# A change to a kernel

A Trainium2 kernel in raw Bass. Each change is traced through the code before it is run; then its result is given, and at the end why.

## The inputs

From the reference program:

~~~python
kernel_name = 'mk_adj_ffn_d2_adj_r2_4f2064'
~~~

The reference program's inputs, by name, type and shape:

~~~text
x: float32 [2048, 512]
adj: float32 [2048, 2048]
L0_gnn_W_seq: float32 [512, 512]
L0_gnn_a1: float32 [32]
L0_gnn_a2: float32 [32]
L0_gnn_W_out: float32 [512, 512]
L0_gnn_b_out: float32 [512]
L0_ffn_gate_w: float32 [512, 8]
L0_ffn_w_gate: float32 [8, 512, 384]
L0_ffn_w_up: float32 [8, 512, 384]
L0_ffn_w_down: float32 [8, 384, 512]
L1_ffn_Wr: float32 [512, 8]
L1_ffn_br: float32 [8]
L1_ffn_W1: float32 [8, 512, 2048]
L1_ffn_b1: float32 [8, 2048]
L1_ffn_W2: float32 [8, 2048, 512]
L1_ffn_b2: float32 [8, 512]
~~~

## The kernel

This version passes the check below. Parts that the changes do not touch are left out, as marked.

~~~python
import math
from contextlib import ExitStack
import concourse.bass as bass
from concourse import mybir
F32 = mybir.dt.float32
F32R = mybir.dt.float32r
BF16 = mybir.dt.bfloat16
FP8 = mybir.dt.float8e4
U32 = mybir.dt.uint32
I32 = mybir.dt.int32
ALU = mybir.AluOpType
ACT = mybir.ActivationFunctionType
AX = mybir.AxisListType
RMAX = bass.bass_isa.ReduceOp.max
P = 128
N = 2048
D = 512
NT = N // P
KD = D // P
H = 16
DH = D // H
C1 = DH + 1
# ... lines 23 to 31 left out
WC = D + 2 * H
# ... lines 33 to 39 left out
START = 3
# ... lines 41 to 57 left out
    def __init__(self, eng, sem, passed=None):
        self.eng, self.sem, self.n, self.off, self.passed = eng, sem, 0, 0, passed
    def link(self, ins):
        self.n += 1
        ins.then_inc(self.sem, 1)
        self.hold()
# ... lines 64 to 83 left out
    def sem(self, name):
        s = self.nc.alloc_semaphore(f"{self.tag}_{name}")
        SPENT.append(s)
        return s
# ... lines 88 to 143 left out
def front(nc, k, adj, x, W_seq, a1, a2, seq, rowsum, isolated, mean, rstd, bn, adj8, mask, s1_row, vals, s1, s2,
          ea, eb, g, ns2, big_s2, s1_rows, adjT_dram, rows_in, spilled, done):
    HC = D // 2 + H
# ... lines 147 to 149 left out
    with ExitStack() as st:
# ... lines 151 to 153 left out
        a_spare, prod, s1T, xn = spare[:, 0:N], spare[:, N:2 * N], spare[0:H, 2 * N:3 * N], spare[:, 3 * N:3 * N + 2 * D]
        iso8 = spare[:, 3 * N + 2 * D:3 * N + 3 * D].bitcast(FP8)
        flat = vals[:].rearrange("p u t w s c -> p (u t w s c)")
        w = flat[:, 0:2 * KD * HC].rearrange("p (k f n) -> p k f n", k=KD, f=2)
        ab = flat[:, 3 * NT * 2 * C1:3 * NT * 2 * C1 + N].bitcast(BF16).rearrange("p (u n) -> p u n", u=2)
        a_rows = spare[:, 3 * N + 3 * D:3 * N + 3 * D + 2 * DH].rearrange("p (m d) -> p m d", m=2)
        ones_h = spare[0:H, 3 * N + 3 * D + 2 * DH:3 * N + 3 * D + 2 * DH + P]
# ... lines 161 to 166 left out
        dif, pos = (prod[:, n * NT * H:(n + 1) * NT * H].rearrange("p (t h) -> p t h", h=H) for n in (1, 2))
        top, high_row = c.sb("top", [P, H]), c.sb("high_row", [H, 1])
        diag_h = c.sb("diag_h", [H, H])
# ... lines 170 to 177 left out
        varied, rooted, normed, x_turned, high, low = (
            c.sem(n) for n in ("varied", "rooted", "normed", "x_turned", "high", "low"))
# ... lines 180 to 213 left out
        def sync(sp):
# ... lines 215 to 218 left out
            def load_x(q):
                sp.dma_start(seq[:, 4 * q:4 * q + 4].rearrange("p t h c -> p t (h c)")[:, :, 0:D],
# ... lines 221 to 224 left out
            sp.dma_start(a_rows[:, 0, :], a1.rearrange("(a d) -> a d", a=1).to_broadcast([P, DH])).then_inc(a_in, 16)
            sp.dma_start(a_rows[:, 1, :], a2.rearrange("(a d) -> a d", a=1).to_broadcast([P, DH])).then_inc(a_in, 16)
# ... lines 227 to 240 left out
            for u in range(2):
                sp.wait_ge(cast, NT - 2 + u)
                sp.dma_start(s1_row[:, u, :], s1_rows[u:u + 1, :].to_broadcast([P, N])).then_inc(rows_in[u], 16)
# ... lines 244 to 248 left out
        def gpsimd(pool):
# ... lines 250 to 254 left out
            ch.link(pool.tensor_tensor(wide, w[:, :, 1, 0:D // 2].rearrange("p k (h d) -> p k h d", d=DH),
                                       a_rows[:, 1:2, :].rearrange("p (a b) d -> p a b d", a=1).to_broadcast([P, KD, H // 2, DH]), ALU.mult))
# ... lines 257 to 261 left out
            ch.link(pool.tensor_tensor(w[:, :, 1, D // 2 + H // 2:HC], wide[:, :, :, 0], wide[:, :, :, 1], ALU.add))
            pool.sem_inc(wa_done, 1)
            pool.wait_ge(copied, 2 * NT)
            pool.memset(seq[:, :, :, DH:C1], 1.0).then_inc(pool_ready, 1)
# ... lines 266 to 268 left out
            prepare(Chain(pool, ch_p), seq, ea, eb, vals, 0, 0)
        def scalar(act):
# ... lines 271 to 284 left out
            def high_part(p):
# ... lines 286 to 288 left out
                act.copy(hi[p % 2][:], xT[p % 2][:]).then_inc(high, 1)
            def keep(p):
                for f in range(2):
                    act.wait_ge(summed, 2 * p + f + 1)
                    act.copy((s1, s2)[f][:, p, :], out[f][:, D // 2:HC]).then_inc(scored, 1)
                    act.copy(seq[:, p, 8 * f:8 * f + 8, 0:DH], out[f][:, 0:D // 2].rearrange("p (h d) -> p h d", d=DH)
# ... lines 295 to 306 left out
            for n, (what, i) in enumerate(ORDER):
# ... lines 308 to 320 left out
                elif what == "T":
                    misc_wait(act, (what, i))
                    act.copy(s1T[:, 512 * i:512 * i + 512], misc[0:H, :]).then_inc(row_kept, 1)
                elif (what, i) == ("M", 1):
                    act.wait_ge(difs, 1)
                    act.activation(ea[:], dif, ACT.Exp).then_inc(exps, 1)
                    act.activation(eb[:], dif, ACT.Exp, scale=SLOPE).then_inc(exps, 1)
# ... lines 328 to 333 left out
        def vector(dve):
            ch = Chain(dve, ch_v)
            def variances(q):
                tiles = slice(4 * q, 4 * q + 4)
                dve.wait_ge(x_in[q], 16)
                for n in members(tiles):
                    dve.bn_stats(bn[:, n, :], seq[:, n].rearrange("p h c -> p (h c)")[:, 0:D]).then_inc(ch_v, 1)
# ... lines 341 to 354 left out
            def norm(p):
                if p >= 2:
                    dve.wait_ge(x_turned, p - 1)
                dve.tensor_scalar(xn[:, (p % 2) * D:(p % 2 + 1) * D], seq[:, p].rearrange("p h c -> p (h c)")[:, 0:D],
                                  mean[:, p:p + 1], rstd[:, p:p + 1], ALU.subtract, ALU.mult).then_inc(normed, 1)
            def low_part(p):
                dve.wait_ge(high, p + 1)
                dve.tensor_tensor(lo[p % 2][:], xT[p % 2][:], hi[p % 2][:], ALU.subtract).then_inc(low, 1)
            def isolate(q):
# ... lines 364 to 367 left out
                dve.tensor_tensor(diag, k.identb[:].rearrange("p (a n) -> p a n", a=1).to_broadcast([P, 4, P]),
                                  isolated[:, 4 * q:4 * q + 4].rearrange("p (t a) -> p t a", a=1).to_broadcast([P, 4, P]),
# ... lines 370 to 375 left out
            def fill(q):
# ... lines 377 to 380 left out
                dve.tensor_tensor(adj8[:].bitcast(I32)[:, :, words], raw[:].bitcast(I32)[:, :, words],
                                  iso8.bitcast(I32)[:, words].rearrange("p (a n) -> p a n", a=1).to_broadcast([P, NT, P]),
# ... lines 383 to 386 left out
            for m, f in ((0, 0), (0, 1), (1, 0)):
                ch.link(dve.tensor_tensor(half, w[:, :, f, 0:D // 2].rearrange("p k (h d) -> p k h d", d=DH),
                                          a_rows[:, m:m + 1, :].rearrange("p (a b) d -> p a b d", a=1).to_broadcast([P, KD, H // 2, DH]), ALU.mult))
                ch.link(dve.tensor_reduce(w[:, :, m, D // 2 + f * H // 2:D // 2 + (f + 1) * H // 2], half, AX.X, ALU.add))
# ... lines 391 to 396 left out
            dve.tensor_tensor(w_lo[:], w, w_hi[:], ALU.subtract).then_inc(w_split, 1)
            evacuate(0)
            low_part(0)
            for what, i in ORDER[1:]:
# ... lines 401 to 421 left out
                elif (what, i) == ("M", 0):
                    misc_wait(dve, (what, i))
                    dve.tensor_reduce(high_row[:], misc[0:H, 0:P], AX.X, ALU.max).then_inc(maxed, 1)
                    dve.wait_ge(maxed, 1)
                    dve.tensor_scalar(diag_h[:], k.ident[0:H, 0:H], high_row[:], None, ALU.mult).then_inc(diag_h_ready, 1)
                elif (what, i) == ("M", 1):
                    misc_wait(dve, (what, i))
                    mrow = misc[:, 0:H].rearrange("p (a h) -> p a h", a=1).to_broadcast([P, NT, H])
                    dve.tensor_tensor(dif, s2[:], mrow, ALU.subtract).then_inc(difs, 1)
# ... lines 431 to 434 left out
        def tensor(pe):
# ... lines 436 to 449 left out
                        pe.wait_ge(scored, 2 * p + f - 1)
                    three_pass(pe, out[f][:], [(hi[p % 2][:, j, :], lo[p % 2][:, j, :], w_hi[:, j, f, :], w_lo[:, j, f, :])
                                               for j in range(KD)]).then_inc(summed, 1)
            def adjacency(t):
                pe.wait_ge(cast, t + 1)
                for f in range(2):
                    if t:
                        until_evacuated(pe, t - 1, f)
                    for j in range(NT // 2):
                        mm = pe.transpose(turned_ps[f][:, j, :], ab[:, t % 2, (8 * f + j) * P:(8 * f + j + 1) * P], k.identb[:])
                    mm.then_inc(turned, 1)
            for n, (what, i) in enumerate(ORDER):
                if what in "TIM":
                    misc_free(pe, MISC.index((what, i)))
                if what == "A":
                    adjacency(i)
                elif what == "P":
                    if i == 0:
                        turn(0)
                        pe.wait_ge(w_split, 1)
                    project(i)
                elif what == "T":
                    pe.wait_ge(scored, 8 * i + 7)
                    for q in range(4):
                        mm = pe.transpose(misc[0:H, q * P:(q + 1) * P], s1[:, 4 * i + q, :], k.ident[:])
                    mm.then_inc(misc_set, 1)
                elif what == "I":
                    pe.wait_ge(diag_ready, i + 1)
                    pe.matmul(misc[:], k.ones[:], diag.rearrange("p t n -> p (t n)"), start=True, stop=True).then_inc(misc_set, 1)
                elif i == 0:
                    pe.wait_ge(topped, 1)
                    pe.transpose(misc[0:H, 0:P], top[:], k.ident[:]).then_inc(misc_set, 1)
                else:
                    pe.wait_ge(diag_h_ready, 1)
                    pe.wait_ge(pool_ready, 1)
                    pe.matmul(misc[:, 0:H], ones_h, diag_h[:], start=True, stop=True).then_inc(misc_set, 1)
        return sync, gpsimd, scalar, vector, tensor
def prepare(ch, seq, ea, eb, vals, h, b):
    high = upper(vals)
    for w, e in ((0, ea), (1, eb)):
        ch.eng.tensor_tensor(vals[:, b, :, w, 0, :], seq[:, :, bass.ds(h, 1), :].rearrange("p t h c -> p t (h c)"),
                             e[:, :, bass.ds(h, 1)].to_broadcast([P, NT, C1]), ALU.mult).then_inc(ch.sem, 1)
    ch.n += 2
    ch.hold()
    for s in range(2):
        ch.link(ch.eng.tensor_tensor(vals[:, b, :, :, s + 1, :], vals[:, b, :, :, s, :], high[:, b, :, :, s, :], ALU.subtract))
def upper(vals):
    return vals[:].bitcast(BF16).rearrange("p u t w s (c z) -> p u t w s c z", z=2)[:, :, :, :, :, :, 1]
def attention(nc, k, adj8, mask, s1_row, vals, seq, ea, eb, g, ns2, big_s2, s1_rows, tables, tags, totals, rows_in, spilled, done,
              x, x_next, x_in, W_out, w_next, w_in, colhalf):
    HB = NT // 2
    HW = N // 2
    NQ = NT // 4
    COMPARED = [(2, 5, 7, 10, 13, 15)] + [(7, 11, 15)] * (H - 1)
    SPLIT = ((1, 2, 3), (1, 3))
    FLIPS = sum(len(quads) for quads in SPLIT)
    def compares(h, last):
        return sum(len(at) for at in COMPARED[:h]) + sum(j <= last for j in COMPARED[h])
    def steps(h, last):
        return NT * h + last + 1 - compares(h, last)
    def masks_made(h, j):
        return j + 1 if h == 0 else NT + NQ * (h - 1) + j // 4 + 1
    def flips(h, half, q):
        return FLIPS * h + half * len(SPLIT[0]) + SPLIT[half].index(q) + 1
    def until_used(eng, h, j):
        if h >= 2 and j < NT - 1:
            eng.wait_ge(mask_used, (h - 2) * (NT - 1) + j + 1)
        elif h >= 2:
            eng.wait_ge(half_done, START + 2 * (h - 1))
        elif h == 1:
            eng.wait_ge(spilled[j // 4], 16)
    with ExitStack() as st:
        c = Ctx(nc, st, "attn")
        below = [c.sb(f"below{half}", [P, len(quads), 4, HW], FP8) for half, quads in enumerate(SPLIT)]
        high = upper(vals)
        sums = c.sb("sums", [P, HB, 2 * C1])
        num, inv = c.sb("num", [P, HB, C1]), c.sb("inv", [P, 2, HB, 1])
        acc = [c.ps(f"acc{u}", [P, HB, 256]) for u in range(2)]
        stepped, compared, masked, flipped = c.sem("stepped"), c.sem("compared"), c.sem("masked"), c.sem("flipped")
        mask_used, half_done, acc_free = c.sem("mask_used"), c.sem("half_done"), c.sem("acc_free")
# ... lines 530 to 536 stand in the diff
                    n = table.shape[0] // P
                    first, last = n * (h - 2) // (H - 4), n * (h - 1) // (H - 4)
                    sp.dma_start(table[first * P:last * P, :].rearrange("(b p) d -> p b d", p=P),
                                 k.zeros[:, 0:table.shape[1]].rearrange("p (a d) -> p a d", a=1).to_broadcast([P, last - first, table.shape[1]])
                                 ).then_inc(cleared, 16)
            for h in range(2, H):
                sp.wait_ge(stepped, steps(h - 2, NT - 1))
                sp.wait_ge(compared, compares(h - 2, NT - 1))
                sp.dma_start(s1_row[:, h % 2, :], s1_rows[h:h + 1, :].to_broadcast([P, N])).then_inc(rows_in[h % 2], 16)
                if h < H - 2:
                    clear(h)
            sp.dma_start(tags.rearrange("(b p) c -> p b c", p=P),
                         k.no_token[:].rearrange("p (a c) -> p a c", a=1).to_broadcast([P, tags.shape[0] // P, 2])
                         ).then_inc(cleared, 16)
            for sums_of in totals:
                sp.dma_start(sums_of[N:N + P, :], k.zeros[:, 0:D]).then_inc(cleared, 16)
            sp.wait_ge(half_done, START + 2 * (H - 1))
            sp.dma_start(w_next, W_out.rearrange("(k p) n -> p k n", p=P)).then_inc(w_in, 16)
            for q in range(4):
                sp.dma_start(x_next[:, 4 * q:4 * q + 4, :],
                             x[512 * q:512 * q + 512, :].rearrange("(t p) d -> p t d", p=P)).then_inc(x_in, 16)
            sp.wait_ge(cleared, 16 * len(tables) * (H - 4) + 16 + 16 * len(totals))
        def scalar(act):
            act.wait_ge(done.cast, NT)
            act.wait_ge(done.exps, 3)
            act.wait_ge(done.misc_set, done.uses)
            for h in range(H):
                u = h % 2
                act.wait_ge(rows_in[u], 16 * (h // 2 + 1))
                for j in range(NT):
                    if j in COMPARED[h]:
                        continue
                    until_used(act, h, j)
                    if h == 0 and j == 14:
                        act.wait_ge(done.adj_done, 4)
                    act.activation(mask[u][:, j, :], s1_row[:, u, :], ACT.Sigmoid, bias=big_s2[:, j, h:h + 1],
                                   scale=BIG, saturate=False).then_inc(stepped, 1)
            act.wait_ge(stepped, steps(H - 1, NT - 1))
            copied_bits = big_s2[:].rearrange("p t h -> p (t h)").bitcast(FP8)
            for j in range(NT):
                for half in range(2):
                    act.activation(copied_bits, adj8[:, j, half * HW:(half + 1) * HW], ACT.Copy,
                                   accum_out=colhalf[:, half, j:j + 1], saturate=False).then_inc(columns, 1)
                    act.wait_ge(columns, 2 * j + half + 1)
        def gpsimd(pool):
            ch = Chain(pool, ch_p, passed_p)
            pool.sem_inc(parts_ready, 1)
# ... lines 584 to 592 stand in the diff
                for half in range(2):
                    pool.wait_ge(inverted, 2 * h + half + 1)
                    pool.sem_inc(passed_p, 1)
                    tiles = slice(half * HB, (half + 1) * HB)
                    values = seq[:, tiles, bass.ds(h, 1), 0:DH].rearrange("p t h c -> p t (h c)")
                    packed = seq[:, tiles].rearrange("p t h c -> p t (h c)")[:, :, bass.ds(h * DH, DH)]
                    pool.tensor_tensor(packed, values, inv[:, half].to_broadcast([P, HB, DH]), ALU.mult).then_inc(divided, 1)
            with pool.Fori(0, H // 2 - 1) as i:
                ch.loop(i, 2 * LINKS)
                head(2 * i, 0)
                head(2 * i + 1, 1)
            assert ch.n == 2 * LINKS
            ch.off = (H // 2 - 2) * 2 * LINKS
            head(H - 2, 0)
            divide(H - 1)
        def vector(dve):
            ch = Chain(dve, ch_v)
            def compare(h, j):
                u = h % 2
                until_used(dve, h, j)
                dve.tensor_scalar(mask[u][:, j, :], s1_row[:, u, :], ns2[:, j, h:h + 1], None,
                                  ALU.is_gt, saturate=False).then_inc(compared, 1)
            def words(x, j, n):
                return x[:, j:j + n, :].rearrange("p t n -> p (t n)").bitcast(I32)
            def apply(h, j, n):
                last = j + n - 1
                if compares(h, last):
                    dve.wait_ge(compared, compares(h, last))
                dve.wait_ge(stepped, steps(h, last))
                dve.tensor_tensor(words(mask[h % 2], j, n), words(mask[h % 2], j, n), words(adj8, j, n),
                                  ALU.bitwise_and).then_inc(masked, 1)
            def flip(h, half, q):
                if h:
                    dve.wait_ge(half_done, START + 2 * (h - 1) + half + 1)
                dve.wait_ge(masked, masks_made(h, 4 * q + 3))
                cols = slice(half * HW, (half + 1) * HW)
                dve.tensor_tensor(below[half][:, SPLIT[half].index(q)].bitcast(I32), adj8[:, 4 * q:4 * q + 4, cols].bitcast(I32),
                                  mask[h % 2][:, 4 * q:4 * q + 4, cols].bitcast(I32), ALU.bitwise_xor).then_inc(flipped, 1)
            def first_masks():
                dve.wait_ge(done.cast, NT)
                dve.wait_ge(done.exps, 3)
                dve.wait_ge(done.misc_set, done.uses)
                dve.wait_ge(done.summed, 2 * NT)
                dve.wait_ge(done.adj_done, 4)
                dve.wait_ge(rows_in[0], 16)
                for q in range(NQ):
                    for j in range(4 * q, 4 * q + 4):
                        if j in COMPARED[0]:
                            compare(0, j)
                    for j in range(4 * q, 4 * q + 4):
                        apply(0, j, 1)
                    if q in SPLIT[0]:
                        flip(0, 0, q)
            def masks(h, q):
                if q == 0:
                    dve.wait_ge(rows_in[h % 2], 16 * (h // 2 + 1))
                for j in COMPARED[h]:
# ... lines 650 to 655 stand in the diff
                if n:
                    dve.wait_ge(combined, n)
                dve.tensor_reduce(sums[:].rearrange("p b (w c) -> p b w c", w=2),
                                  acc[half][:, :, 0:6 * C1].rearrange("p b (w s c) -> p b w c s", w=2, s=3),
                                  AX.X, ALU.add).then_inc(acc_free, 1)
                dve.wait_ge(acc_free, n + 3)
                gh = g[:, half * HB:(half + 1) * HB, h:h + 1]
                ch.link(dve.tensor_tensor(num[:], sums[:, :, C1:2 * C1], gh.to_broadcast([P, HB, C1]), ALU.mult))
                tiles = slice(half * HB, (half + 1) * HB)
                dve.tensor_tensor(seq[:, tiles, h, :], sums[:, :, 0:C1], num[:], ALU.subtract).then_inc(combined, 1)
                dve.wait_ge(combined, n + 1)
                if n >= 2:
                    dve.wait_ge(divided, n - 1)
                dve.reciprocal(inv[:, half], seq[:, tiles, h, DH:C1]).then_inc(inverted, 1)
            first_masks()
# ... lines 671 to 676 stand in the diff
                        masks(h + 1, 2 * half)
                        masks(h + 1, 2 * half + 1)
                    if half == 1 and h + 1 < H:
                        for q in SPLIT[0]:
                            flip(h + 1, 0, q)
                    combine(h, half)
        def tensor(pe):
            pe.sem_inc(half_done, START)
            pe.sem_inc(acc_free, 2)
            for sem, count in ((done.evacuated, 2 * NT - done.shared), (done.evacuated_a, done.shared), (done.copied, 2 * NT), (done.scored, 2 * NT), (done.iso_kept, 4),
                               (done.row_kept, 4), (done.difs, 2), (done.posed, 1)):
                pe.wait_ge(sem, count)
            for h in range(H):
                u = h % 2
                for half in range(2):
                    pe.wait_ge(acc_free, 2 * h + half + 1)
                    if half == 0:
                        pe.wait_ge(parts_ready, h + 1)
                    for j in range(NT):
                        q = j // 4
                        if half == 0 and (j % 4 == 0 or h == 0):
                            pe.wait_ge(masked, masks_made(h, j))
                        if j % 4 == 0 and q in SPLIT[half]:
                            pe.wait_ge(flipped, flips(h, half, q))
                        both = high[:, u, j].rearrange("p w s c -> p (w s c)")
                        for b in range(HB):
                            cols = slice(half * HW + b * P, half * HW + (b + 1) * P)
                            o = acc[half][:, b, 0:6 * C1]
                            if q in SPLIT[half]:
                                first, second = 3 * C1, below[half][:, SPLIT[half].index(q), j % 4, b * P:(b + 1) * P]
                            else:
                                first, second = 6 * C1, adj8[:, j, cols]
                            mm = pe.matmul(o[:, 0:first], mask[u][:, j, cols], both[:, 0:first],
                                           start=(j == 0 and b % 2 == 0), stop=(j == NT - 1), skip_group_check=True)
                            mm = pe.matmul(o[:, 3 * C1:6 * C1], second, both[:, 3 * C1:6 * C1],
                                           start=False, stop=(j == NT - 1), skip_group_check=True)
                            if half == 1 and b == HB - 1 and j < NT - 1:
                                mm.then_inc(mask_used, 1)
                    mm.then_inc(half_done, 1)
        return sync, gpsimd, scalar, vector, tensor
def run_stages(nc, stages):
    with nc.Block() as block:
        @block.sync
        def _(sp):
            for sync, _, _, _, _ in stages:
                sync(sp)
        @block.gpsimd
        def _(pool):
            for _, gpsimd, _, _, _ in stages:
                gpsimd(pool)
        @block.scalar
        def _(act):
            for _, _, scalar, _, _ in stages:
                scalar(act)
        @block.vector
        def _(dve):
            for _, _, _, vector, _ in stages:
                vector(dve)
        @block.tensor
        def _(pe):
            for _, _, _, _, tensor in stages:
                tensor(pe)
class Constants:
    pass
def make_constants(nc, c):
    k = Constants()
    k.ident = c.sb("ident", [P, P])
    k.identb = c.sb("identb", [P, P], BF16)
    k.before = c.sb("before", [P, P], BF16)
    k.ones = c.sb("ones", [P, P], BF16)
    k.zerob = c.sb("zerob", [P, P], BF16)
    k.zeros = c.sb("zeros", [P, ROW])
    k.expert_id = c.sb("expert_id", [P, E])
    k.block_start = c.sb("block_start", [P, N // BR])
    k.block_id = c.sb("block_id", [P, NB0 - E])
    k.no_token = c.sb("no_token", [P, 2])
    return k
PASSED = [slice(0, 4), slice(4, 8), slice(8, 12), slice(12, 14), slice(14, 16)]
PASSED_OF = [g for g, tiles in enumerate(PASSED) for _ in range(tiles.start, tiles.stop)]
MAGIC = float(0x5f3759df)
# ... lines 757 to 762 left out
        ch.link(ch.eng.scalar_tensor_tensor(out=t, in0=out, scalar=-0.5, in1=out, op0=ALU.mult, op1=ALU.mult))
        ch.link(ch.eng.tensor_tensor(t, t, value, ALU.mult))
        ch.link(ch.eng.scalar_tensor_tensor(out=out, in0=t, scalar=1.5, in1=out, op0=ALU.add, op1=ALU.mult))
def project_route(nc, k, wide, w, w_in, b_out, x_sb, x_in, isolated, colhalf, colsum, spare, W_r, put_at, table, spill,
# ... lines 767 to 769 left out
    with ExitStack() as st:
# ... lines 771 to 811 left out
        turned, high, low, summed = (c.sem(n) for n in ("turned", "high", "low", "summed"))
# ... lines 813 to 831 left out
        with nc.Block() as block:
            @block.sync
            def _(sp):
                sp.dma_start(bias[:], b_out.rearrange("(a d) -> a d", a=1).to_broadcast([P, D])).then_inc(loaded, 16)
# ... lines 836 to 858 left out
            def _(act):
                def high_part(t):
# ... lines 861 to 863 left out
                    act.copy(hi[t % R][:], xT[t % 2][:]).then_inc(high, 1)
# ... lines 865 to 908 left out
                for n in range(3):
                    act.copy(ahead.high[n][:], ahead.raw[n][:]).then_inc(ahead.w_high, 1)
            @block.vector
            def _(dve):
                ch = Chain(dve, ch_s)
                def low_part(t):
                    dve.wait_ge(high, t + 1)
                    if t >= R:
                        dve.wait_ge(summed, t - R + 1)
                    dve.tensor_tensor(lo[t % R][:], xT[t % 2][:], hi[t % R][:], ALU.subtract).then_inc(low, 1)
# ... lines 919 to 936 left out
                def spread(row, n):
                    return row.rearrange("p (a e) -> p a e", a=1).to_broadcast([P, n, E])
                def choose(g):
# ... lines 940 to 951 left out
                    for q in range(TOPK):
                        dve.tensor_tensor(hot[:, q, tiles, :], spread(k.expert_id[:], n),
                                          chosen[:, tiles, q:q + 1].to_broadcast([P, n, E]), ALU.is_equal).then_inc(ch_s, 1)
# ... lines 955 to 957 left out
                    ch.link(dve.tensor_tensor(gap[:, tiles], best[:, tiles, 1], best[:, tiles, 0], ALU.subtract))
                    dve.wait_ge(scaled, g + 1)
                    dve.tensor_tensor(gap[:, tiles], gap[:, tiles], rstd[:, tiles], ALU.mult).then_inc(gapped, 1)
                def place(g):
# ... lines 962 to 977 left out
                    for part in seconds(g):
                        ch.link(dve.tensor_tensor(second(part)[:, :, D + 1], wide[:, part, D + 1], tail[:, part], ALU.mult))
# ... lines 980 to 982 left out
                dve.tensor_tensor(pick_rows[:], k.ident[:, 0:1].to_broadcast([P, P]), k.ident[:, 64:65].to_broadcast([P, P]),
                                  ALU.add).then_inc(bias_split, 1)
                for j in range(KD):
                    dve.wait_ge(w_high, j + 1)
                    dve.tensor_tensor(w_lo[j][:], w[:, j, :], w_hi[j][:], ALU.subtract).then_inc(w_low, 1)
# ... lines 988 to 990 left out
                dve.tensor_tensor(bias_parts[P // 2:P, :], bias[P // 2:P, :], bias_parts[P // 2:P, :], ALU.subtract).then_inc(bias_split, 1)
                low_part(1)
                dve.wait_ge(x_in, 64)
                for s in range(STEPS):
# ... lines 995 to 1003 left out
                    if s == 0:
# ... lines 1005 to 1009 left out
                        dve.tensor_tensor(w_r[:], w_r[:], w_mean[:].rearrange("p (a e) -> p a e", a=1).to_broadcast([P, KD, E]),
                                          ALU.subtract).then_inc(centred, 1)
# ... lines 1012 to 1015 left out
                        for part in (slice(0, NT - 1), slice(NT - 1, NT)):
                            ch.link(dve.tensor_copy(second(part)[:, :, D], token[:, part]))
# ... lines 1018 to 1025 left out
                ch.link(dve.tensor_tensor(cmp[:], count[:].rearrange("p a e -> p e a").to_broadcast([P, E, N // BR - 1]),
                                          k.block_start[:, 1:].rearrange("p (a t) -> p a t", a=1).to_broadcast([P, E, N // BR - 1]), ALU.is_gt))
# ... lines 1028 to 1031 left out
                ch.link(dve.tensor_tensor(cmpb[:], spread(ends[:, 1:E + 1], NB0 - E),
                                          k.block_id[:].rearrange("p (b a) -> p b a", a=1).to_broadcast([P, NB0 - E, E]), ALU.is_le))
# ... lines 1034 to 1039 left out
                ch.link(dve.tensor_tensor(skipped[:], k.block_id[:], skipped[:], ALU.subtract))
# ... lines 1041 to 1045 left out
            def _(pe):
# ... lines 1047 to 1052 left out
                def multiply(t, parts):
                    if 0 in parts:
                        pe.wait_ge(low, t + 1)
                        if t >= R:
                            pe.wait_ge(added, t - R + 1)
                        if t == 0:
                            pe.wait_ge(bias_split, 2)
                        pe.matmul(out[t % R][:], pick_rows[:], bias_parts[:], start=True, stop=False)
                    for j in parts:
                        if t == 0:
                            pe.wait_ge(w_low, j + 1)
                        pe.matmul(out[t % R][:], hi[t % R][:, j, :], w_hi[j][:], start=False, stop=False)
                        pe.matmul(out[t % R][:], hi[t % R][:, j, :], w_lo[j][:], start=False, stop=False)
                        mm = pe.matmul(out[t % R][:], lo[t % R][:, j, :], w_hi[j][:], start=False, stop=(j == KD - 1))
                    if KD - 1 in parts:
                        mm.then_inc(summed, 1)
# ... lines 1069 to 1103 left out
                for s in range(STEPS):
                    if s + 2 < NT:
                        turn(s + 2)
                    if s < NT:
                        multiply(s, (0, 1))
# ... lines 1109 to 1113 left out
                    if s < NT:
                        multiply(s, (2, 3))
# ... lines 1116 to 1124 left out
def experts_gated(nc, k, block_expert, block_row, wide, table, w_gate, w_up, w_down, totals, ahead):
    SB = BR // P
    with ExitStack() as st:
# ... lines 1128 to 1132 left out
        wg_hi, wu_hi = ([ahead.high[n], c.sb(("wg_hi", "wu_hi")[n], [P, KD, I0], F32R)] for n in range(2))
        wg_lo, wu_lo = ([ahead.low[n], c.sb(("wg_lo", "wu_lo")[n], [P, KD, I0], F32R)] for n in range(2))
        wd_hi, wd_lo = [ahead.high[2], c.sb("wd_hi", [P, KI, D], F32R)], [ahead.low[2], c.sb("wd_lo", [P, KI, D], F32R)]
# ... lines 1136 to 1153 left out
        with nc.Block() as block:
# ... lines 1155 to 1186 left out
            def _(pool):
                for p in range(NB0):
# ... lines 1189 to 1192 left out
                    for s in range(SB):
                        pool.wait_ge(evac, START + SB * p + s + 1)
# ... lines 1195 to 1199 left out
            def _(pe):
# ... lines 1201 to 1206 left out
                def step(p, r, at, left):
# ... lines 1208 to 1218 left out
                    for m in range(KI):
                        pe.wait_ge(h_split, KI * p + m + 1)
                        for s in range(SB):
                            if m == 0:
                                pe.wait_ge(evac, START + SB * (p - 1) + s + 1)
# ... lines 1224 to 1263 left out
            def _(dve):
                dve.sem_inc(evac, START)
                dve.sem_inc(landed, START)
                def split_w(p, n, r):
                    dve.wait_ge(w_high, 3 * p + n + 1)
                    dve.tensor_tensor(lows[r][n][:], raws[r][n][:], highs[r][n][:], ALU.subtract).then_inc(w_low, 1)
                def split_x(p):
                    dve.wait_ge(x_high, p + 1)
                    dve.tensor_tensor(x_lo[:], xT_ps[:], x_hi[:], ALU.subtract).then_inc(x_split, 1)
                def take_labels(p, r):
                    dve.tensor_copy(weight[:, r, :], x[:, SB * r:SB * r + SB, D + 1]).then_inc(told, 1)
                    dve.wait_ge(landed, START + p - 1)
# ... lines 1276 to 1279 left out
                def split_h(p, m):
                    dve.wait_ge(h_high, KI * p + m + 1)
                    dve.tensor_tensor(h_lo[m][:], h[:, m, :], h_hi[m][:], ALU.subtract).then_inc(h_split, 1)
# ... lines 1283 to 1313 left out
def diffuse(nc, k, adjT_dram, adj, x_sb, totals, rowsum, colsum, z_hi, z_lo, rows, W_r, b_r, xn, put_at, table, spill, tag_of, passed, load_ahead):
# ... lines 1315 to 1324 left out
    with ExitStack() as st:
# ... lines 1326 to 1368 left out
        made, high, low, row_kept = (c.sem(n) for n in ("made", "high", "low", "row_kept"))
# ... lines 1370 to 1372 left out
        loaded, stored, stripped, high2, low2, multiplied, finished = (
            c.sem(n) for n in ("loaded", "stored", "stripped", "high2", "low2", "multiplied", "finished"))
# ... lines 1375 to 1378 left out
        passed.built, passed.stripped, passed.multiplied, passed.finished, passed.stored, passed.put = built, stripped, multiplied, finished, stored, put
# ... lines 1380 to 1386 left out
        def build(eng, half, j):
# ... lines 1388 to 1391 left out
            eng.tensor_tensor(s[:, j % R, :], a[:, j % R, :], at[:, j % R, :], ALU.subtract).then_inc(built, 1)
        def sync(sp):
# ... lines 1394 to 1422 left out
            sp.dma_start(bias[:], b_r.rearrange("(a d) -> a d", a=1).to_broadcast([P, E])).then_inc(loaded, 16)
# ... lines 1424 to 1445 left out
        def scalar(act):
# ... lines 1447 to 1450 left out
            def strip(b):
                if b >= RS:
                    act.wait_ge(multiplied, b - RS + 1)
# ... lines 1454 to 1470 left out
            for g, tiles in enumerate(JOINED):
# ... lines 1472 to 1474 left out
                for j in members(tiles):
# ... lines 1476 to 1481 left out
                    act.copy(z_hi[:, j, :], z[:, j % R, :]).then_inc(high, 1)
# ... lines 1483 to 1501 left out
        def tensor(pe):
# ... lines 1503 to 1506 left out
            def product(b, j):
# ... lines 1508 to 1517 left out
                if j == NT - 1:
                    mm.then_inc(multiplied, 1)
# ... lines 1520 to 1586 left out
        def vector(dve):
            ch = Chain(dve, ch_s)
            def spread(row, n):
                return row.rearrange("p (a e) -> p a e", a=1).to_broadcast([P, n, E])
# ... lines 1591 to 1614 left out
            def low_parts(g):
                for j in members(JOINED[g]):
                    build(dve, 0, j)
                    dve.wait_ge(high, j + 1)
                    dve.tensor_tensor(z_lo[:, j, :], z[:, j % R, :], z_hi[:, j, :], ALU.subtract).then_inc(low, 1)
# ... lines 1620 to 1623 left out
            def low_part(j):
                dve.wait_ge(high2, j + 1)
                dve.tensor_tensor(z_lo[:, j, :], rows[:, j, :], z_hi[:, j, :], ALU.subtract).then_inc(low2, 1)
            def finish(b):
                dve.wait_ge(multiplied, b + 1)
# ... lines 1629 to 1632 left out
            def normalize(g):
# ... lines 1634 to 1638 left out
                for n in members(tiles):
                    dve.tensor_scalar(xn[:, n, :], x_sb[:, n, :], mean[:, n:n + 1], rstd[:, n:n + 1],
                                      ALU.subtract, ALU.mult).then_inc(normed, 1)
            def choose(g):
# ... lines 1643 to 1658 left out
                for q in range(TOPK):
                    dve.tensor_tensor(hot[q][:, tiles, :], spread(k.expert_id[:], n),
                                      chosen[:, tiles, q:q + 1].to_broadcast([P, n, E]), ALU.is_equal).then_inc(ch_s, 1)
# ... lines 1662 to 1722 left out
            dve.tensor_tensor(w[:], w[:], w_mean[:].rearrange("p (a e) -> p a e", a=1).to_broadcast([P, KD, E]),
                              ALU.subtract).then_inc(centred, 1)
# ... lines 1725 to 1736 left out
            dve.tensor_tensor(gap[:], best[:, :, 1], best[:, :, 0], ALU.subtract).then_inc(gapped, 1)
# ... lines 1738 to 1743 left out
def experts_mlp(nc, k, table, put_at, tag_of, tags, W1, b1, W2, b2, total, out, passed, z_hi, z_lo, x_at, wide_at):
# ... lines 1745 to 1747 left out
    with ExitStack() as st:
# ... lines 1749 to 1760 left out
        def after(name, shape, dt=F32):
# ... lines 1762 to 1786 left out
        def load_ahead(sp, part):
            if part == 0:
# ... lines 1789 to 1792 left out
            chunk(sp, 0, 2 * part)
            chunk(sp, 0, 2 * part + 1)
# ... lines 1795 to 1822 left out
        def tensor(pe):
            pe.sem_inc(h_low, START)
            pe.sem_inc(y_done, START)
# ... lines 1826 to 1846 left out
            def last_chunk():
                e, n = E - 1, NC - 1
                pe.wait_ge(w_low, 2 * NC * e + NC + n + 1)
                for s in range(CT):
                    for m in range(MC):
                        pe.wait_ge(h_low, START + (HID // P) * e + n * MC + m + 1)
# ... lines 1853 to 1856 left out
            def down_chunk(e, n):
                pe.wait_ge(w_low, 2 * NC * e + NC + n + 1)
                for m in range(MC):
                    pe.wait_ge(h_low, START + (HID // P) * e + n * MC + m + 1)
                    for s in range(CT):
                        if n == 0 and m == 0:
                            pe.wait_ge(y_done, START + CT * e)
# ... lines 1864 to 1882 left out
        def scalar(act):
# ... lines 1884 to 1896 left out
            def gelus(e, n):
                for m in range(MC):
                    g = (HID // P) * e + n * MC + m
                    act.wait_ge(up, g + 1)
                    act.wait_ge(h_low, START + (HID // P) * e + max(n * MC + m - 1, 0))
# ... lines 1902 to 1905 left out
            act.wait_ge(passed.multiplied, NT)
# ... lines 1907 to 1923 left out
        def vector(dve):
            dve.wait_ge(b1_turned, 1)
            dve.tensor_copy(b1_col[:].rearrange("p e m -> p (e m)"), xT_ps[0][:, 0:P]).then_inc(b1_ready, 1)
            def w_part(e, n):
                dve.wait_ge(w_high, 2 * NC * e + n + 1)
                dve.tensor_tensor(w_lo[n % 2], raw[n % R][:], w_hi[n % 2][:], ALU.subtract).then_inc(w_low, 1)
            def x_parts(e):
                for j in range(KD):
                    dve.wait_ge(x_high, KD * e + j + 1)
                    dve.tensor_tensor(x_lo[:, j, :], xT_ps[j % 2][:], x_hi[:, j, :], ALU.subtract).then_inc(x_low, 1)
            def h_parts(e, n):
                for m in range(MC):
                    dve.wait_ge(h_high, (HID // P) * e + n * MC + m + 1)
                    dve.tensor_tensor(h_lo[n * MC + m][:], hf[:, m % 2, :], h_hi[n * MC + m][:], ALU.subtract).then_inc(h_low, 1)
# ... lines 1938 to 1984 left out
        def gpsimd(pool):
# ... lines 1986 to 1991 left out
            for e in range(E):
                if e:
                    pool.wait_ge(y_done, START + CT * e)
                    pool.wait_ge(added, 16 * CT * (e - 1))
                pool.dma_start(b2_row[:], b2[e:e + 1, :].to_broadcast([P, D])).then_inc(b2_in, 16)
# ... lines 1997 to 2000 left out
                for s in range(CT):
                    pool.wait_ge(y_done, START + CT * e + s + 1)
# ... lines 2003 to 2013 left out
            for s in range(CT):
                pool.wait_ge(y_done, START + CT * (E - 1) + s + 1)
# ... lines 2016 to 2019 left out
def graph_moe_kernel(nc, x, adj, W_seq, a1, a2, W_out, b_out, gate_w, w_gate, w_up, w_down, Wr, br, W1, b1, W2, b2, out):
# ... lines 2021 to 2023 left out
    s1_rows = scratch("s1_rows", [H, N])
# ... lines 2025 to 2029 left out
    with ExitStack() as st:
# ... lines 2031 to 2038 left out
        with ExitStack() as st1:
            c1 = Ctx(nc, st1, "one")
            wide_at = nc.sbuf_base
            seq = c1.sb("seq", [P, NT, H, C1])
# ... lines 2043 to 2045 left out
            wide = seq[:].rearrange("p t h c -> p t (h c)")
            rows = wide[:, :, 0:D]
            ahead, st_ahead = Constants(), st1.enter_context(ExitStack())
            with ExitStack() as st2:
# ... lines 2050 to 2056 left out
                with ExitStack() as st3:
# ... lines 2058 to 2060 left out
                    vals = c3.sb("vals", [P, 2, NT, 2, 3, C1])
                    ea, eb, g, ns2, big_s2 = (c3.sb(n, [P, NT, H]) for n in ("ea", "eb", "g", "ns2", "big_s2"))
                    done = Constants()
                    with ExitStack() as st4:
                        s1, s2 = (Ctx(nc, st4, "first").sb(n, [P, NT, H]) for n in ("s1", "s2"))
                        first = front(nc, k, adj, x, W_seq, a1, a2, seq, rowsum, isolated, mean, rstd, bn, adj8, mask, s1_row, vals,
                                      s1, s2, ea, eb, g, ns2, big_s2, s1_rows, adjT_dram, rows_in, spilled, done)
                    then = attention(nc, k, adj8, mask, s1_row, vals, seq, ea, eb, g, ns2, big_s2, s1_rows, [sent0, sent1, extra0], tags1,
# ... lines 2069 to 2080 left out
                ahead.high, ahead.low = parts[0:3], parts[3:6]
# ... lines 2082 to 2084 left out
            with ExitStack() as st2:
# ... lines 2086 to 2092 left out
                with ExitStack() as st3:
# ... lines 2094 to 2096 left out
                    first = diffuse(nc, k, adjT_dram, adj, x_sb, [total0, extra0], rowsum, colsum, z_hi, z_lo, rows, Wr, br, xn, put_at,
                                    sent1, total, tag, passed, lambda sp, part: passed.load_ahead(sp, part))
# ... lines 2099 to 2122 left out
~~~

## The check

Each version is built for the chip and then run in the instruction-level simulator with its race detector on. The run must end, and the outputs must be finite and agree with the reference within bounds. A version can fail by a data race, a semaphore race, a deadlock, NaN or inf, wrong values, a read of memory that it has not written, or a refusal by the build. The simulator fills memory that was never written with NaN and refuses most reads of bytes that still belong to an earlier tile.

## Change 1, to the kernel above

~~~diff
--- before.py
+++ after.py
@@ -530,7 +530,8 @@
         parts_ready, ch_p, ch_v = (c.sem(n) for n in ("parts_ready", "pool_chain", "dve_chain"))
         cleared, combined, columns = c.sem("cleared"), c.sem("combined"), c.sem("columns")
         passed_p, inverted, divided = c.sem("passed_pool"), c.sem("inverted"), c.sem("divided")
-        LINKS = 4
+        LINKS = 2
+        multiplied = c.sem("multiplied")
         def sync(sp):
             def clear(h):
                 for table in tables:
@@ -584,9 +585,11 @@
             pool.wait_ge(done.turned, 2 * NT)
             pool.wait_ge(masked, NT)
             def head(h, u):
-                pool.wait_ge(half_done, START + 2 * h)
+                pool.wait_ge(multiplied, 2 * (h + 1))
                 pool.sem_inc(passed_p, 1)
-                prepare(ch, seq, ea, eb, vals, h + 1, 1 - u)
+                for part in range(2):
+                    ch.link(pool.tensor_tensor(vals[:, 1 - u, :, :, part + 1, :], vals[:, 1 - u, :, :, part, :],
+                                               high[:, 1 - u, :, :, part, :], ALU.subtract))
                 pool.sem_inc(parts_ready, 1)
                 divide(h)
             def divide(h):
@@ -650,6 +653,13 @@
                     if j // 4 == q:
                         compare(h, j)
                 apply(h, 4 * q, 4)
+            def multiply(h):
+                dve.wait_ge(parts_ready, max(h - 1, 1))
+                if h >= 2:
+                    dve.wait_ge(half_done, START + 2 * (h - 1))
+                for w, e in ((0, ea), (1, eb)):
+                    dve.tensor_tensor(vals[:, h % 2, :, w, 0, :], seq[:, :, h, :], e[:, :, h:h + 1].to_broadcast([P, NT, C1]),
+                                      ALU.mult).then_inc(multiplied, 1)
             def combine(h, half):
                 n = 2 * h + half
                 dve.wait_ge(half_done, START + n + 1)
@@ -671,6 +681,8 @@
             for h in range(H):
                 for half in range(2):
                     if half == 0:
+                        if h + 1 < H:
+                            multiply(h + 1)
                         for q in SPLIT[1]:
                             flip(h, 1, q)
                     if h + 1 < H:
~~~

### Trace

1. The diff, hunk by hunk.
 - Hunk 1: `LINKS` goes from 4 to 2, and semaphore `multiplied` is added.
 - Hunk 2: in pool's `head`, the wait on `half_done` becomes `pool.wait_ge(multiplied, 2 * (h + 1))`. `prepare` becomes two linked subtracts that write slots 1 and 2 of `vals[:, 1-u]`.
 - Hunk 3: new `multiply(h)` on dve writes slot 0 of `vals[:, h % 2]` for w = 0 and 1, from `seq[:, :, h, :]` and `ea`/`eb`.
 - Hunk 4: dve calls `multiply(h + 1)` at the start of half 0 of head h, for h = 0..14.

2. Chain counts. The old `prepare` gave two increments of `ch.sem`, one hold, then two links: 4 per head. The new head has two links: 2 per head. The loop body runs two heads, so `assert ch.n == 2 * LINKS` sees 4 == 4. After 7 trips the semaphore is 28; `ch.off` = 6 * 4 = 24 and n = 4 give 28. The last `head(14, 0)` continues with 29 and 30. The bodies of `hold` and `loop` (lines 64 to 83) are left out; the count handed to them is right.

3. `multiplied` counts. `multiply(1)` brings it to 2, and `head(0)` waits for 2. `multiply(8)` brings 16, and `head(7)` waits for 16. `multiply(15)` brings 30, and `head(14)` waits for 30. In the loop the value is 2*(2i+1) or 2*(2i+2), as affine as the old `START + 2 * h`. Only dve increments it, through an in-order queue, and the value required is the full total, so both products have finished.

4. Does part 0 read finished data? `vals[..., 0, :]` is written by dve before that wait passes. `high[:, 1 - u, :, :, part, :]` is the attention function's own `upper(vals)`, with the shape p t w c that `prepare` used. Part 1 reads slot 1, and `ch.link` holds between the two. Closed.

5. Can PE see slot 0 unfinished? PE for head h waits `parts_ready >= h + 1`. Pool adds 1 at the start and 1 after each head, so h + 1 comes after `head(h - 1)`, which itself waited for `multiplied >= 2h`. That chain covers dve's writes and the held subtracts.

6. Can `multiply(h)` overwrite a buffer in use? For h = 2, `vals[:, 0]` was used by head 0. `half_done >= START + 2` means both halves of head 0 ended, and `parts_ready >= 1` follows the front's `prepare`. For h = 9, `half_done >= START + 16` ends head 7, and `parts_ready >= 8` is what `head(6)` adds after preparing head 7, so pool's reads of that slot are over. For h = 15, START + 28 ends head 13, and `parts_ready >= 14` is `head(12)`. Pool's own writes to slots 1 and 2 lost their direct wait on PE, but `multiplied` increments only after dve passed the same `half_done` value. Covered.

7. `multiply(1)` has no `half_done` wait. What held `vals[:, 1]` before? One `u` is NT*2*3*C1 = 3168 words, and `ab` begins at word 3 * 16 * 2 * 33 = 3168, exactly at u = 1. PE transposes read `ab`. Pool has `pool.wait_ge(done.turned, 2 * NT)` for that, but it sits after `pool.sem_inc(parts_ready, 1)`, so `parts_ready >= 1` does not bring it to dve. `first_masks` has no wait on `turned` either. This is the suspicious spot.

8. Following it. The last transposes (t = 15, f = 0 and 1) go to `turned_ps` and each increments `turned`. The Trainium skill's PSUM page states that neither GpSimd nor DMA can touch PSUM, so ACT or DVE evacuates them. PE's list confirms it: `done.evacuated` reaches `2 * NT - done.shared` and `done.evacuated_a` reaches `done.shared`. The evacuation of (15, 1) needs `turned` at 32. If dve does it, the wait is earlier in dve's own stream. If act does it, act passes that wait in `front` before its attention activations, and dve waits on `stepped` for them in `apply(0, j, 1)`. Either way dve is behind the reads of `ab` before `multiply(1)`. The evacuation lines themselves are left out, but PSUM cannot be read correctly without that wait. The writes to `ab` are behind `dve.wait_ge(done.cast, NT)`. `w` takes 2*4*272 = 2176 words, inside u = 0. Whether other scratch sits in the tail of u = 1 is in left-out lines.

9. Inputs of `multiply`. `ea` and `eb`: dve waited `done.exps, 3`. `seq` values: act's copies are behind pool's `wait_ge(copied, 2 * NT)`, followed by the memset of the ones column with `pool_ready`. PE waits `pool_ready` before the M1 matmul, which increments `misc_set`, and dve waits `done.misc_set, done.uses`. Pool's later `parts_ready` carries `copied` too. The ones are written before the read.

10. Collisions in `seq`. `multiply(h + 1)` reads words 33(h+1) to 33(h+1)+32 per tile. Pool can then be dividing at most head h - 1, writing 32(h-1) to 32h-1. For h = 1 that is 66..98 against 0..31; for h = 14, 495..527 against 416..447. Disjoint. `combine(h + 1)` writes the read words later on dve, after a `half_done` value that lies behind `parts_ready` and so behind `multiplied`.

11. Deadlock? At iteration 0 dve waits `parts_ready >= 1`, met at pool's start. Pool's `masked >= NT` comes from `first_masks`, already issued. At iteration h, `half_done >= START + 2h` was already awaited by `combine(h - 1, 1)`. `parts_ready >= h` needs `head(h - 2)`, which needs `multiply(h - 1)` and `divide(h - 3)`, and the latter needs `inverted` from `combine(h - 3, 1)`; all are earlier. `combine(h, 0)` needs `divided >= 2h - 1`, from pool after `head(h - 1)` with `multiplied >= 2h`, issued in iteration h - 1. PE's head h half 1 needs `flip(h, 1, q)`, which follows `multiply(h + 1)`, whose waits concern only head h - 1 and before. No cycle.

12. Legality. The dve output, `seq[:, :, h, :]` and the broadcast `e[:, :, h:h+1]` are all [P, 16, 33] in SBUF, fp32, starting at partition 0; no quadrant mismatch arises. The values are the same fp32 product. One more semaphore is spent against the 256 on the core, of which some are reserved; the total cannot be formed from the printed lines. Its name carries the attention tag. Removing pool's `half_done` wait leaves `divide` guarded by `inverted`, which dve raises after its own `half_done` wait.

13. The prefetch at `half_done >= START + 30` writes `w_next` and `x_next`. The old pool read `ea`, `eb` and `seq` for head 15 with only START + 28 behind it; the new dve reads precede `flip(14, 1, q)`, which PE needs before that count, so they end earlier.

14. Weighing. The riskiest new access is dve's write of `vals[:, 1]` in `multiply(1)` over `ab`. It is closed by the evacuations' dependence on `turned`, carried through dve's stream or through `stepped`. Buffer reuse is closed by `half_done >= START + 2 * (h - 1)` together with `parts_ready`. What remains is unseen scratch, the semaphore total and the hidden chain body. The forecast is a pass.

Verdict before the run: it passes the check (chance of passing: 85 in 100).

### Result

The version passed the check. It also gave the right result on a Trainium2 chip.

## Why change 1 passed

A near version failed with a data race:

~~~text
RaceCondition: Single-core race (core 0)
READ(one_seq) without proper synchronization with prior op WRITE(one_seq) which is Pool instruction #27, but this READ is only synchronized with Pool instructions through #26.
Prior Instruction I-248 :  PL Memset wait:S[front_copied]>=32 out=[dt.float32@one_seq_set+32:[[8448, 128], [33, 256]]] mode=Const constant=1065353216  update:S[front_pool_ready]++1
Current Instruction I-1463 : DVE TensorTensor out=[dt.float32@heads_vals_set+3168:[[6336, 128], [198, 16], [1, 33]]] in=[dt.float32@one_seq_set+33:[[8448, 128], [528, 16], [1, 33]], dt.float32@heads_ea_set+1:[[256, 128], [16, 16], [0, 33]]] op=AluOpType.mult  update:S[attn_multiplied]++1
~~~

From that version to this one:

~~~diff
--- before.py
+++ after.py
@@ -655,7 +655,7 @@
                 apply(h, 4 * q, 4)
             def multiply(h):
+                dve.wait_ge(parts_ready, max(h - 1, 1))
                 if h >= 2:
                     dve.wait_ge(half_done, START + 2 * (h - 1))
-                    dve.wait_ge(parts_ready, h - 1)
                 for w, e in ((0, ea), (1, eb)):
                     dve.tensor_tensor(vals[:, h % 2, :, w, 0, :], seq[:, :, h, :], e[:, :, h:h + 1].to_broadcast([P, NT, C1]),
~~~

The weakest place is the first call, `multiply(1)`. DVE now reads all 33 words per tile of `seq[:, :, 1, :]`, and the last is the ones column that Pool's `pool.memset(seq[:, :, :, DH:C1], 1.0)` writes. The unchanged kernel left this product to Pool.

The near version had no `parts_ready` wait for h = 1, since its wait stood under `if h >= 2`. The message names exactly this pair: Pool's memset at offset 32, step 33, and DVE's read from offset 33 into `vals` at 3168. DVE was ordered only through Pool #26, and the memset is #27.

`dve.wait_ge(parts_ready, max(h - 1, 1))` now asks for 1. Pool makes that increment after the front's `prepare`, which follows the memset in program order, reads the ones, and holds on its own chain. The rule, from the message and the code: DVE needs a wait that leads back to the completion of the memset itself.

For h = 2 to 15 the same line asks for h - 1, as before, and `half_done >= START + 2 * (h - 1)` protects the reused `vals` slot. The near version's run shows only the first-call fault.

The trace in hindsight. The forecast was right, but the ones column was closed by the wrong chain. In step 9 the waits are quoted rightly and the conclusion does hold in this version, but it does not follow from them: "PE waits `pool_ready` before the M1 matmul ... The ones are written before the read". The near version kept that chain, yet DVE was ordered only through Pool #26, not memset #27. The printed wait is `pool_ready, 1`; likely an earlier increment, in left-out lines, meets it. The ordering comes from `parts_ready >= 1`, which step 9 credits only with `copied`.

The counts in steps 2, 3, 6, 7, 10 and 11 recompute correctly. Step 8 rested on left-out evacuation lines, steps 2 and 4 partly on the hidden chain body. The pass settles for the checker the `ab` overlap, the semaphore total and the hidden scratch; the chip also gave the right result.

To carry over. When a product moves from Pool to DVE, list every earlier Pool write it reads, constant columns included, and check that the first call too has a wait reached only after that write. A wait of 1 on a semaphore whose other increments are not visible does not prove which instruction met it.
